# A change to a kernel

A Trainium2 kernel in raw Bass. Each change is traced through the code before it is run; then its result is given, and at the end why.

## The inputs

From the reference program:

~~~python
kernel_name = 'mk_gps_d2_gnn_r16_c71a63'
~~~

The reference program's inputs, by name, type and shape:

~~~text
x: float32 [625, 512]
src: int32 [20000]
dst: int32 [20000]
edge_weight: float32 [20000]
L0_gnn_weight: float32 [512, 512]
L0_mix_Wq: float32 [512, 512]
L0_mix_bq: float32 [512]
L0_mix_Wk: float32 [512, 512]
L0_mix_bk: float32 [512]
L0_mix_Wv: float32 [512, 512]
L0_mix_bv: float32 [512]
L0_mix_Wp: float32 [512, 512]
L0_mix_bp: float32 [512]
L0_ffn_ln1_g: float32 [512]
L0_ffn_ln1_b: float32 [512]
L0_ffn_Wq: float32 [512, 512]
L0_ffn_bq: float32 [512]
L0_ffn_Wk: float32 [512, 512]
L0_ffn_bk: float32 [512]
L0_ffn_Wv: float32 [512, 512]
L0_ffn_bv: float32 [512]
L0_ffn_Wo: float32 [512, 512]
L0_ffn_bo: float32 [512]
L0_ffn_gate_W: float32 [512, 8]
L0_ffn_gate_b: float32 [8]
L0_ffn_W1: float32 [8, 512, 2048]
L0_ffn_b1: float32 [8, 2048]
L0_ffn_W2: float32 [8, 2048, 512]
L0_ffn_b2: float32 [8, 512]
L1_gnn_Wq: float32 [2, 512, 512]
L1_gnn_bq: float32 [2, 512]
L1_gnn_Wk: float32 [2, 512, 512]
L1_gnn_Wv: float32 [2, 512, 512]
L1_gnn_Wo: float32 [2, 512, 512]
L1_gnn_bo: float32 [2, 512]
L1_gnn_W1: float32 [2, 128, 512]
L1_gnn_b1: float32 [2, 128]
L1_gnn_W2: float32 [2, 512, 128]
L1_gnn_b2: float32 [2, 512]
L1_gnn_g1: float32 [2, 512]
L1_gnn_beta1: float32 [2, 512]
L1_gnn_g2: float32 [2, 512]
L1_gnn_beta2: float32 [2, 512]
L1_gnn_ln_g: float32 [512]
L1_gnn_ln_b: float32 [512]
L1_mix_qkv_weight: float32 [1536, 512]
L1_mix_proj_weight: float32 [512, 512]
L1_mix_proj_bias: float32 [512]
L1_ffn_Wg: float32 [512, 8]
L1_ffn_W1: float32 [8, 512, 128]
L1_ffn_b1: float32 [8, 128]
L1_ffn_W2: float32 [8, 128, 512]
L1_ffn_b2: float32 [8, 512]
~~~

## The kernel

This version passes the check below. Parts that the changes do not touch are left out, as marked.

~~~python
from contextlib import ExitStack
import concourse.bass as bass
from concourse import mybir
F32 = mybir.dt.float32
BF16 = mybir.dt.bfloat16
FP16 = mybir.dt.float16
I32 = mybir.dt.int32
U32 = mybir.dt.uint32
F32R = mybir.dt.float32r
ALU = mybir.AluOpType
ACT = mybir.ActivationFunctionType
AX = mybir.AxisListType.X
N = 625
D = 512
P = 128
KC = D // P
NC = 5
# ... lines 18 to 25 stand in the diff
TT = 64
MAXT = (N + EX * (TT - 1)) // TT
KT = -(-N // TT)
F1 = 128
HD = 64
# ... lines 31 to 38 stand in the diff
COLS = {}
_n = 0
for _name, _w in [("mix_bq", 4), ("ln1_g", 4), ("ln1_b", 4), ("ffn_bq", 4), ("ffn_bk", 4)] + [
        (f"{v}{l}", w) for l in range(2) for v, w in
# ... lines 43 to 45 left out
    _n += _w
NCOL = _n
ROWS = {n: i for i, n in enumerate(
    ["mix_bk", "mix_bv", "mix_bp", "ffn_bv", "ffn_bo", "ln1_g", "ln1_b", "ln_g", "ln_b", "proj_b"])}
# ... lines 50 to 57 stand in the diff
    ("wo1", 8, "v"), ("nv", 5, "a"), ("ffa1", 2, "a"), ("ffb1", 8, "v"), ("nkv", 4, "v"), ("gN", 5, "a"),
    ("no", 10, "v"), ("noT", 5, "a"),
    ("np", 5, "v"), ("zT", 5, "a"), ("gate1", 1, "v"), ("h1a", 4, "v"), ("pb", 4, "a"), ("h1b", 12, "v"),
    ("o1", 5, "v"),
]
UNIT = []
FIRST = {}
COUNT = {s: k for s, k, _ in STAGES}
for _s, _k, _e in STAGES:
    FIRST[_s] = len(UNIT)
    UNIT += [_e[i % len(_e)] for i in range(_k)]
def freed_count(engine, unit):
    return sum(e == engine for e in UNIT[:unit + 1])
def build(nc, ins, out):
    ctx = ExitStack()
    with ctx:
        def sem(name):
            return ctx.enter_context(nc.semaphore(name))
        def sb(name, shape, dt=F32):
            return ctx.enter_context(nc.sbuf_tensor(name, shape, dt))
        xres = sb("xres", [NP, NC, D])
        cnt_adj = sb("cnt_adj", [NP, NC, N])
        ident = sb("ident", [P, P])
        cols = sb("cols", [P, NCOL])
        rows = sb("rows", [NP, len(ROWS), D])
        gate_b = sb("gate_b", [NP, EX])
        onesf = sb("onesf", [P, P])
        upper = sb("upper", [NP, NP])
        twos = sb("twos", [EX, NP])
        b2rows = sb("b2rows", [EX, D])
        gateW = sb("gateW", [P, KC * EX + WMIN])
        gateW1 = sb("gateW1", [P, KC * EX + WMIN])
        ffW1 = sb("ffW1", [P, KC, F1])
# ... lines 91 to 102 stand in the diff
            for d in dims:
                n *= d
            v = arena[0:p, off:off + n]
            if len(dims) == 2:
                return v.rearrange("p (a b) -> p a b", b=dims[1])
            if len(dims) == 3:
                return v.rearrange("p (a b c) -> p a b c", b=dims[1], c=dims[2])
            return v
        o_ring = 8192
        o_T = o_ring + 2 * KC * D
        o_N = o_T + 3 * KC * N
        o_A = o_N + 3 * NC * D
        o_M = o_A + 8500
# ... lines 116 to 125 stand in the diff
                n *= d
# ... lines 127 to 133 stand in the diff
                return v.rearrange("p (a b) -> p a b", b=dims[1])
# ... lines 135 to 151 stand in the diff
        kt = [at(o_A + (2 + i) * N, P, N) for i in range(2)]
        o_v = o_A + 4 * N
        vv = [at(o_v + i * NC * P, NP, NC, P) for i in range(2)]
        o_s = o_v + 2 * NC * P
        Sx = [[at(o_s + (2 * u + h) * N, NP, N) for h in range(2)] for u in range(3)]
        o_p = o_s + 6 * N
        PT = at(o_p, NP, 2 * NC, 2 * NP)
# ... lines 159 to 172 stand in the diff
        xs = at(o_E, TT, D)
        xsT = at(o_E + 1024, P, KC, TT)
        hT = at(o_E + 1280, P, FC, TT)
        hs = at(o_E + 2304, P, FF // 2)
        ys = at(o_E + 3328, P, D // 2)
        eb2 = [at(o_E + 3584 + i * D // 2, P, D // 2) for i in range(2)]
        assert o_E + 3584 + D <= AR
        yg = at(o_N, NP, NC, D)
        l1W1 = at(0, P, KC, EX * F1)
        l1W2 = at(4096, P, EX, D)
        oa[0] = o_A
        pbl = take(NP, 2, NC, P)
        PB = take(P, 2, N)
        hb = take(P, 4, 320)
        h1T = at(o_T + KC * N, P, EX, N)
        psum = ctx.enter_context(nc.psum_tensor("psum", [P, 8 * 512], F32))
        def bank(b, p, w, off=0):
            return psum[0:p, 512 * b + off:512 * b + off + w]
        xs_dram = nc.dram_tensor("token_rows", [(MAXT + 2) * TT, D], F32, kind="Internal").ap()
        ys_dram = nc.dram_tensor("expert_rows", [MAXT * TT, D], F32, kind="Internal").ap()
        unit_full, freed_a, freed_v = sem("unit_full"), sem("freed_a"), sem("freed_v")
        ld_edges, ld_x, ld_const = sem("ld_edges"), sem("ld_x"), sem("ld_const")
# ... lines 195 to 213 stand in the diff
                "wq", "wk", "wv", "proj", "qk", "vc", "tail", "score", "max", "exp", "sum", "prob", "pT", "pTc",
                "av", "ctx")})
        gates_ready, slots_ready, scattered, zero_rows = (
            sem("gates_ready"), sem("slots_ready"), sem("scattered"), sem("zero_rows"))
        gathered = [sem(f"gathered{c}") for c in range(NC)]
        M = {n: sem(f"moe_{n}") for n in (
            "first0", "first1", "second0", "second1", "xs", "xsT", "xsTv", "h", "hs", "hT", "ha", "y", "yv",
            "st", "done")}
        p_top, pb_l = sem("p_top"), sem("pb_l")
        gl_in, gl_out = sem("gl_in"), sem("gl_out")
        h_in, h_g = sem("h_in"), sem("h_g")
        l1w, b2w = sem("l1w"), sem("b2w")
        x_done, stored = sem("x_done"), sem("stored")
        def full(eng, stage, i):
            eng.wait_ge(unit_full, FIRST[stage] + i % COUNT[stage] + 1)
        def stage_out(eng, stage, upto=None):
            last = FIRST[stage] + (COUNT[stage] if upto is None else upto) - 1
            for e, s in (("a", freed_a), ("v", freed_v)):
                if e in UNIT[FIRST[stage]:last + 1]:
                    eng.wait_ge(s, freed_count(e, last))
        def unit_bank(stage, i):
            return (FIRST[stage] + i) % 8
# ... lines 236 to 242 left out
        def _(sp):
            sp.dma_start(srci, ins["src"]).then_inc(ld_edges, 16)
            sp.dma_start(dsti, ins["dst"]).then_inc(ld_edges, 16)
            sp.dma_start(wgt, ins["edge_w"]).then_inc(ld_edges, 16)
            sp.dma_start(xres[:], ins["x"]).then_inc(ld_x, 16)
# ... lines 248 to 253 stand in the diff
            sp.dma_start(gateW[:, 0:KC * EX], ins["gateW"]).then_inc(ld_const, 16)
            sp.dma_start(gateW1[:, 0:KC * EX], ins["gateW1"]).then_inc(ld_const, 16)
            def ring_load(n):
                full(sp, RING[n - 2][1], -1)
                sp.dma_start(ring[n % 2], ins[RING[n][0]]).then_inc(ld_ring[n % 2], 16)
            def attention_loads(a, name, between=lambda: None):
# ... lines 260 to 265 left out
                    if i:
                        sp.wait_ge(s["proj"], 6 * (i - 1) + 6)
                    sp.dma_start(aw[:, 2:3], ins[name][i][:, 2:3]).then_inc(s["wv"], 16)
                load(0)
# ... lines 270 to 282 stand in the diff
            def second_weights(buf, expert):
                sp.dma_start(EW2[buf], ins["moeW2"][expert]).then_inc(M[f"second{buf}"], 16)
                for q in range(2):
# ... lines 286 to 288 left out
            full(sp, "ao", -1)
            second_weights(0, 0)
            full(sp, "gate0", -1)
# ... lines 292 to 295 left out
            with sp.Fori(0, EX // 2 - 1) as i:
                for buf in range(2):
                    end = sp.value_load(tiles[0:1, 1, bass.ds(i * 2 + (buf + 1), 1)], min_val=1, max_val=MAXT)
                    sp.wait_ge(M["h"], end * 2)
                    first_weights(buf, i * 2 + (buf + 2))
                    sp.wait_ge(M["yv"], end + 1)
# ... lines 302 to 317 left out
            full(sp, "ffb0", -1)
            ff_loads(1)
            stage_out(sp, "ffa0")
            stage_out(sp, "ffb0")
            attention_loads(2, "att2")
            for n in range(11, 12):
                ring_load(n)
            sp.wait_ge(x_done, NC)
            sp.dma_start(out, xres[:]).then_inc(stored, 16)
# ... lines 327 to 358 stand in the diff
                full(pool, "tT", c)
                pool.tensor_tensor(N3[:, c, :], N3[:, c, :], row("ln1_g"), ALU.mult).then_inc(token_rows, 1)
            for c in range(NC):
                pool.wait_ge(token_rows, c + 1)
                pool.tensor_tensor(N3[:, c, :], N3[:, c, :], row("ln1_b"), ALU.add).then_inc(token_rows, 1)
            pool.wait_ge(token_rows, 2 * NC)
            pool.wait_ge(zero_rows, 16 * (2 * MAXT + 1))
            pool.wait_ge(M["st"], 16)
# ... lines 367 to 376 left out
            with pool.Fori(0, total_tiles) as g:
                pool.wait_ge(M["xsT"], g + 2)
                pool.dma_start(xs, xs_dram[bass.ds((g + 2) * TT, TT), :]).then_inc(M["xs"], 16)
                pool.wait_ge(M["yv"], g + 2)
                for q in range(2):
                    pool.dma_start(ys_dram[bass.ds(g * TT, TT), q * (D // 2):(q + 1) * (D // 2)],
                                   ys[q * TT:(q + 1) * TT, :]).then_inc(M["st"], 16)
            pool.wait_ge(M["st"], total_tiles * 32 + 16)
            pool.wait_ge(M["xs"], total_tiles * 16 + 32)
            pool.wait_ge(M["yv"], total_tiles + 1)
            pool.nop().then_inc(M["done"], 1)
            for c in range(NC):
                pool.indirect_dma_start(
                    out=yg[:, c, :], out_offset=None, in_=ys_dram,
                    in_offset=bass.IndirectOffsetOnAxis(ap=idx[:, c:c + 1], axis=0)).then_inc(gathered[c], 16)
            pool.wait_ge(ln_out, 4 * NC)
            for n, name in enumerate(["ln_b", "proj_b"]):
                for c in range(NC):
                    if n:
                        pool.wait_ge(x_biased, c + 1)
                    pool.tensor_tensor(xres[:, c, :], xres[:, c, :], row(name), ALU.add).then_inc(x_biased, 1)
# ... lines 398 to 400 left out
        def _(pe):
            def take_bank(stage, i):
                n = FIRST[stage] + i
                if n >= 8:
                    e = UNIT[n - 8]
                    pe.wait_ge(freed_a if e == "a" else freed_v, freed_count(e, n - 8))
                return n % 8
            def rows_to_cols(stage, src, ready):
                for c in range(NC):
# ... lines 410 to 413 left out
                    mm.then_inc(unit_full, 1)
            def ring_ready(n):
                pe.wait_ge(ld_ring[n % 2], 16 * (n // 2 + 1))
            def product_rows(stage, srcT, n):
                ring_ready(n)
                for c in range(NC):
                    b = take_bank(stage, c)
                    for k in range(KC):
# ... lines 422 to 487 stand in the diff
                for m in range(KC):
                    b = take_bank(stage, m)
                    for c in range(NC):
                        pe.matmul(bank(b, P, P), kr[:, c, m * P:(m + 1) * P], vr[:, c, m * P:(m + 1) * P],
                                  start=(c == 0), stop=(c == NC - 1))
                    for c in range(NC):
                        mm = pe.matmul(bank(b, P, WMIN, P), kr[:, c, m * P:(m + 1) * P], onesf[0:NP, 0:WMIN],
                                       start=(c == 0), stop=(c == NC - 1))
                    mm.then_inc(unit_full, 1)
            def query_products(stage, qT, w):
                for c in range(NC):
                    for h in range(2):
# ... lines 500 to 503 left out
                        mm.then_inc(unit_full, 1)
# ... lines 505 to 515 left out
            def attention(a, srcT):
# ... lines 517 to 560 left out
                def turned(u):
# ... lines 562 to 635 left out
            with pe.Fori(0, EX // 2) as i:
                for par in range(2):
                    k = pe.value_load(tiles[0:1, 0, bass.ds(i * 2 + par, 1)], min_val=1, max_val=KT)
                    b0 = pe.value_load(tiles[0:1, 1, bass.ds(i * 2 + par, 1)], min_val=0, max_val=MAXT - 1)
# ... lines 640 to 722 left out
            for w in range(2):
                for h in range(2):
# ... lines 725 to 728 left out
                    mm.then_inc(unit_full, 1)
            hidden("h1b", COUNT["h1a"])
            for c in range(NC):
# ... lines 732 to 738 left out
                pe.matmul(bank(b, NP, D), twos[:], b2rows[:], start=False, stop=True).then_inc(unit_full, 1)
        @block.scalar
        def _(act):
            def chunk_view(b):
                return bank(b, P, KC * NP).rearrange("p (k n) -> p k n", k=KC)
            def cols_out(stage, dst):
                for c in range(NC):
                    full(act, stage, c)
                    act.activation(dst[:, :, c * NP:(c + 1) * NP], chunk_view(unit_bank(stage, c)),
                                   ACT.Copy).then_inc(freed_a, 1)
            def rows_out(stage, dst, func=ACT.Copy):
                for c in range(NC):
                    full(act, stage, c)
                    act.activation(dst[:, c, :], bank(unit_bank(stage, c), NP, D), func).then_inc(freed_a, 1)
            def deviation(n):
# ... lines 754 to 791 stand in the diff
            def attention(a, bk):
                s = A[a]
                def projected(i, n):
                    act.wait_ge(s["proj"], 6 * i + n + 1)
                    o, w = HALF[n // 2]
                    src = bank(6 + n % 2, P, w)
                    if n in (0, 3):
                        act.activation(qt[i % 2][:, o:o + w], src, ACT.Identity, bias=nbq[:, i + a * KC:i + a * KC + 1],
                                       scale=-ASCALE).then_inc(s["qk"], 1)
                    elif bk:
                        act.activation(kt[i % 2][:, o:o + w], src, ACT.Identity, bias=col(bk, i)).then_inc(s["qk"], 1)
                    else:
                        act.activation(kt[i % 2][:, o:o + w], src, ACT.Copy).then_inc(s["qk"], 1)
# ... lines 805 to 810 left out
                def turned_out(u):
                    if u >= 2:
                        act.wait_ge(s["av"], u - 1)
                    for h in range(2):
                        act.wait_ge(s["pT"], 3 * u + h + 1)
                        act.activation(PT[:, u % 2 * NC:u % 2 * NC + 4, h * NP:(h + 1) * NP],
                                       bank(3 + h, NP, 4 * NP).rearrange("p (j n) -> p j n", j=4),
                                       ACT.Copy).then_inc(s["pTc"], 1)
                    act.wait_ge(s["pT"], 3 * u + 3)
                    act.activation(PT[:, u % 2 * NC + 4, :], bank(5, NP, 2 * NP), ACT.Copy).then_inc(s["pTc"], 1)
# ... lines 821 to 849 left out
            with act.Fori(0, EX) as e:
                k = act.value_load(tiles[0:1, 0, bass.ds(e, 1)], min_val=1, max_val=KT)
                b0 = act.value_load(tiles[0:1, 1, bass.ds(e, 1)], min_val=0, max_val=MAXT - 1)
                with act.Fori(0, k) as j:
                    g = b0 + j
                    act.wait_ge(M["y"], g + 1)
                    for b in range(2):
                        act.wait_ge(M["hT"], g * 2 + b + 1)
                        for j4 in range(4):
                            for q in range(2):
                                f = q * (FC // 2) + b * 4 + j4
                                done = act.activation(hT[:, f, :], bank(2 + b, P, TT, P * j4 + TT * q),
# ... lines 862 to 894 left out
            for w in range(2):
                for h, (o, n) in enumerate([(0, 4 * NP), (4 * NP, NP)]):
                    full(act, "pb", 2 * w + h)
                    act.activation(PB[:, w, o:o + n], bank(unit_bank("pb", 2 * w + h), P, n), ACT.Copy).then_inc(freed_a, 1)
# ... lines 899 to 905 left out
        def _(ve):
            done = [0]
            def link(ins_):
                done[0] += 1
                ins_.then_inc(dve, 1)
                ve.wait_ge(dve, done[0])
            def chunk_stats(src, c):
                return ve.bn_stats(small[0:NP, 6 * c:6 * c + 6], src[:, c, :])
            def layer_norm(n, src, dst, stats=True):
# ... lines 915 to 921 left out
                mv = small[0:NP, 50:60].rearrange("p (c t) -> p c t", t=2)
                ve.tensor_scalar(small[0:NP, 30:35], mv[:, :, 1], EPS, None, ALU.add).then_inc(ln_var, 1)
                ve.wait_ge(ln_sd, n + 1)
                link(ve.reciprocal(small[0:NP, 60:65], small[0:NP, 40:45]))
                for c in range(NC):
                    i_ = ve.tensor_scalar(dst[:, c, :], src[:, c, :], mv[:, c, 0:1], small[0:NP, 60 + c:61 + c],
# ... lines 928 to 992 stand in the diff
                o, w = HALF[h]
                full(ve, "mq", n)
                b = unit_bank("mq", n)
                ve.tensor_scalar(fm[:, 0, 0:w], bank(b, P, w), col("mix_bq", m), 0.0, ALU.add, ALU.min).then_inc(fm_min, 1)
                link(ve.tensor_scalar(fm[:, 2, 0:w], bank(b, P, w), col("mix_bq", m), 1.0, ALU.add, ALU.add))
                ve.wait_ge(fm_exp, n + 1)
# ... lines 999 to 1004 stand in the diff
                ve.tensor_scalar(fm[0:NP, 0, :], fm[0:NP, 2, :], 0.0, None, ALU.min).then_inc(fm_min, 1)
                ve.wait_ge(fm_exp, 8 + c + 1)
                ve.scalar_tensor_tensor(N1[:, c, :], fm[0:NP, 2, :], 1.0, fm[0:NP, 1, :], ALU.add,
                                        ALU.max).then_inc(freed_v, 1)
                ve.wait_ge(freed_v, freed_count("v", FIRST["mk"] + c))
            for c in range(NC):
                full(ve, "mv", c)
                ve.tensor_tensor(N3[:, c, :], bank(unit_bank("mv", c), NP, D), row("mix_bv"), ALU.add).then_inc(freed_v, 1)
            def diagonal_blocks(stage, hd, turn):
                ve.wait_ge(bd_zero, turn)
                for m in range(KC):
# ... lines 1016 to 1021 left out
                    i_.then_inc(freed_v, 1)
# ... lines 1023 to 1189 left out
            with ve.Fori(0, EX // 2) as i:
                for par in range(2):
                    k = ve.value_load(tiles[0:1, 0, bass.ds(i * 2 + par, 1)], min_val=1, max_val=KT)
                    b0 = ve.value_load(tiles[0:1, 1, bass.ds(i * 2 + par, 1)], min_val=0, max_val=MAXT - 1)
# ... lines 1194 to 1209 left out
            def batch_norm(n, g, beta):
# ... lines 1211 to 1217 left out
                mv = small[:, 460:468].rearrange("p (m t) -> p m t", t=2)
# ... lines 1219 to 1337 left out
~~~

## The check

Each version is built for the chip and then run in the instruction-level simulator with its race detector on. The run must end, and the outputs must be finite and agree with the reference within bounds. A version can fail by a data race, a semaphore race, a deadlock, NaN or inf, wrong values, a read of memory that it has not written, or a refusal by the build. The simulator fills memory that was never written with NaN and refuses most reads of bytes that still belong to an earlier tile. The race detector takes semaphore waits and drains, with what follows from them, as order. Queue order serves between TensorE's matmuls and transposes, except in the row-tile case below; on another engine it does not order a compute instruction's write after an earlier compute instruction's read, whatever the distance. It also counts as data races, when nothing orders them, two engines on one PSUM bank and 32-partition quadrant, reads included; two matmuls from different row tiles of one tiling mode into one bank and quadrant; and two Pool instructions in which different Q7 cores both read or both write the same 16 partitions, the cores being counted from each operand's start partition. A wait on an engine's compute instruction covers its earlier compute instructions. Most reads of SBUF or PSUM bytes last written under another tensor's name are refused, padding included.

## Change 1, to the kernel above

~~~diff
--- before.py
+++ after.py
@@ -18,8 +18,11 @@
 NP = N // NC
 EDGES = 20000
 ET = EDGES // NP
-GT = 4
-EG = ET // GT
+GT = 3
+TP = ET + GT - 1
+DW = 32
+NW = -(-N // DW)
+SW = N + GT
 EX = 8
 FF = 2048
 FC = FF // P
@@ -31,8 +34,6 @@
 PAIRS = D // (2 * HD)
 ASCALE = HD ** -0.5
 HALF = [(0, 312), (312, 313)]
-EVEN = [(0, 312), (312, 314)]
-WIDE = [(0, 512), (512, 113)]
 WMIN = 64
 NO_EDGE = 1.0e30
 EPS = 1e-5
@@ -50,8 +51,8 @@
 RING = [("gnnW", "hp"), ("mixWq", "mq"), ("mixWk", "mk"), ("mixWv", "mv"), ("mixWp", "mp"), ("ffnWo", "ao"),
         ("gnnWo0", "wo0"), ("m1k", "nk"), ("m1q", "nq"), ("gnnWo1", "wo1"), ("m1v", "nv"), ("m1p", "np")]
 STAGES = [
-    ("xnT0", 5, "a"), ("hp", 5, "a"), ("WT", 10, "av"), ("agg", 5, "v"),
-    ("mq", 8, "v"), ("mk", 5, "v"), ("mv", 5, "v"), ("mkv", 4, "v"), ("mo", 10, "v"), ("moT", 5, "a"),
+    ("xnT0", 5, "a"), ("hp", 5, "a"), ("mq", 8, "v"), ("cntR", 10, "v"), ("agg", 5, "v"),
+    ("mk", 5, "v"), ("mv", 5, "v"), ("mkv", 4, "v"), ("mo", 10, "v"), ("moT", 5, "a"),
     ("mp", 5, "v"), ("yT", 5, "a"), ("ao", 5, "v"), ("tT", 5, "a"), ("gate0", 1, "v"), ("rank", 1, "v"),
     ("xnT1", 5, "a"),
     ("wo0", 8, "v"), ("nk", 5, "a"), ("ffa0", 2, "a"), ("ffb0", 8, "v"), ("nq", 8, "a"),
@@ -91,12 +92,9 @@
         ffW2 = sb("ffW2", [P, D])
         small = sb("small", [P, 688])
         idx = sb("idx", [NP, NC], U32)
-        bounds = sb("bounds", [1, 2, EX], I32)
         tiles = sb("tiles", [1, 3, EX], I32)
-        AR = 8192 + 30901
-        with nc.sbuf_tensor("one_dst", [NP, GT, 3, P], F32R) as one_dst_r, \
-                nc.sbuf_tensor("one_src", [NP, GT, N + 1], F32R) as one_src_r:
-            pass
+        EW1_SIZE = KC * FF
+        AR = EW1_SIZE + 30901
         arena = sb("arena", [P, AR])
         def at(off, p, *dims):
             n = 1
@@ -116,10 +114,14 @@
         ring = [at(o_ring + i * KC * D, P, KC, D) for i in range(2)]
         T1, T2, T3 = [at(o_T + i * KC * N, P, KC, N) for i in range(3)]
         N1, N2, N3 = [at(o_N + i * NC * D, NP, NC, D) for i in range(3)]
-        Wrows = at(o_M, NP, NC, N)
-        assert o_M + NC * N <= AR
-        WT = at(o_T + KC * N, NP, NC, N)
-        oa = [o_A]
+        WT = at(o_N + 2 * NC * D, NP, NC, N)
+        o_D = o_N + 2 * NC * D + NC * N + 3
+        assert o_D + TP * 2 * DW <= AR
+        hot_dst = arena[0:NP, o_D:o_D + TP * 2 * DW].bitcast(BF16)
+        hot_dst4 = hot_dst.rearrange("p (t v d) -> p t v d", v=4, d=DW)
+        o_cnt = EW1_SIZE - NC * N
+        cntT = at(o_cnt, NP, NC, N)
+        oa = [0]
         def take(p, *dims, dt=F32):
             n = 1
             for d in dims:
@@ -127,7 +129,7 @@
             w = n if dt in (F32, I32) else (n + 1) // 2
             v = arena[0:p, oa[0]:oa[0] + w]
             oa[0] += w
-            assert oa[0] <= o_M
+            assert oa[0] <= AR
             if dt != F32:
                 v = v.bitcast(dt)[:, 0:n]
             if len(dims) == 2:
@@ -135,17 +137,27 @@
             if len(dims) == 3:
                 return v.rearrange("p (a b c) -> p a b c", b=dims[1], c=dims[2])
             return v
+        one_src = take(NP, GT, SW, dt=BF16)
         srci, dsti = take(NP, ET, dt=I32), take(NP, ET, dt=I32)
         wgt = take(NP, ET)
-        srcf, dstf, dstr = take(NP, ET), take(NP, ET), take(NP, NC, ET)
-        wpart = take(NP, 2, ET)
-        ind, ind2 = take(NP, NC, ET), take(NP, NC, ET)
-        iota_src, iota_dst = take(NP, N + 1, dt=FP16), take(NP, NP + 1, dt=BF16)
+        win_i, low_i = take(NP, ET, dt=I32), take(NP, ET, dt=I32)
+        win, srcf, key = take(NP, ET), take(NP, ET), take(NP, TP)
+        w_hi, w_mid, w_rest = take(NP, ET), take(NP, ET), take(NP, ET)
+        low = take(NP, TP, dt=FP16)
+        w_part = take(NP, 3, TP, dt=BF16)
+        iota_src, iota_dst = take(NP, SW + 1, dt=FP16), take(NP, DW, dt=FP16)
+        iota_w = take(ET // 2, NW)
+        iota_t = take(NW, 2, ET)
         zero_bf = take(NP, P, dt=BF16)
         zero_rows_sb = take(TT, D)
-        iota_g = take(1, 2, EG)
-        g_cnt, g_a, g_b = [take(1, NC, EG) for i in range(3)]
-        g_lo, g_hi, g_n = [take(1, NC) for i in range(3)]
+        t_lo, t_hi = take(ET // 2, 2), take(ET // 2, 2)
+        t_in = take(ET // 2, 2, NW)
+        w_scan = take(NW, ET)
+        w_end = take(NW, 8)
+        w_cols = take(NW, 3)
+        n_i = take(NW, 2, dt=I32)
+        bounds = take(1, 3, WMIN, dt=I32)
+        assert oa[0] <= o_cnt
         aw = at(AR - 3 * KC * P, P, 3, KC * P).rearrange("p w (k n) -> p w k n", n=P)
         oa[0] = o_A
         qt = [at(o_A + i * N, P, N) for i in range(2)]
@@ -159,14 +171,14 @@
         assert o_p + 4 * NC * NP <= AR - 3 * KC * P
         lnc = [at(o_M + i * N, NP, N) for i in range(2)]
         zero_col = ident[0:NP, P - 1:P]
-        oa[0] = o_A
+        oa[0] = o_A + 640
         fm = take(P, 4, D)
         bd = take(P, KC, 132)
         mz = take(NP, 2, 8)
         Q2 = at(o_N + NC * D, P, KC, N)
         N4 = at(o_M, NP, NC, D)
         hid = at(o_A, P, N)
-        GN = at(o_A + 3000, NP, NC, D)
+        GN = at(o_A + 3600, NP, NC, D)
         EW1 = [at(0, P, KC, FF), at(o_ring + 8192, P, KC, FF)]
         EW2 = [at(o_ring, P, FC, D), at(o_ring + 16384, P, FC, D)]
         o_E = o_ring + 3 * 8192
@@ -195,19 +207,20 @@
         ld_ring = [sem(f"ld_ring{i}") for i in range(2)]
         ld_ff = sem("ld_ff")
         consts = sem("consts")
-        dve, actc = sem("dve"), sem("actc")
+        dve = sem("dve")
         ln_var, ln_sd, ln_out = sem("ln_var"), sem("ln_sd"), sem("ln_out")
         bn_var, bn_sd, bn_out = sem("bn_var"), sem("bn_sd"), sem("bn_out")
-        range_full, range_ready, chunk_ind = sem("range_full"), sem("range_ready"), sem("chunk_ind")
-        hot_ready = [sem(f"hot_ready{c}") for c in range(NC)]
-        hot_free = [sem(f"hot_free{c}") for c in range(NC)]
-        hot_plain = [sem(f"hot_plain{c}") for c in range(NC)]
-        hot_scaled = [sem(f"hot_scaled{c}") for c in range(NC)]
-        adj_full, adj_out = sem("adj_full"), sem("adj_out")
+        win_ready, win_turned = sem("win_ready"), sem("win_turned")
+        range_in, range_turned = sem("range_in"), sem("range_turned")
+        range_cols, range_rows, range_ready = sem("range_cols"), sem("range_rows"), sem("range_ready")
+        dst_one, dst_parts = sem("dst_one"), sem("dst_parts")
+        hot_ready, hot_free = sem("hot_ready"), sem("hot_free")
+        win_full, wt_out, cnt_out = sem("win_full"), sem("wt_out"), sem("cnt_out")
         fm_min, fm_exp = sem("fm_min"), sem("fm_exp")
         bd_zero = sem("bd_zero")
         token_rows, x_biased = sem("token_rows"), sem("x_biased")
-        mask_max, mask_ln, nbq_ready = sem("mask_max"), sem("mask_ln"), sem("nbq_ready")
+        mask_max, mask_ln, mask_out = sem("mask_max"), sem("mask_ln"), sem("mask_out")
+        nbq_ready = sem("nbq_ready")
         A = []
         for a in range(3):
             A.append({n: sem(f"att{a}_{n}") for n in (
@@ -248,6 +261,7 @@
             sp.dma_start(ring[0], ins["gnnW"]).then_inc(ld_ring[0], 16)
             sp.dma_start(ring[1], ins["mixWq"]).then_inc(ld_ring[1], 16)
             sp.dma_start(cols[:], ins["cols"]).then_inc(ld_const, 16)
+            sp.wait_ge(ld_x, 16)
             sp.dma_start(rows[:], ins["rows"].partition_broadcast(NP)).then_inc(ld_const, 16)
             sp.dma_start(gate_b[:], ins["gate_b"].partition_broadcast(NP)).then_inc(ld_const, 16)
             sp.dma_start(b2rows[:], ins["l1_b2"]).then_inc(ld_const, 16)
@@ -270,13 +284,16 @@
                 between()
                 for i in range(1, PAIRS):
                     load(i)
-            sp.wait_ge(adj_full, NC)
+            full(sp, "cntR", -1)
+            stage_out(sp, "cntR")
+            sp.wait_ge(zero_rows, 16 * (2 * MAXT + 1))
+            sp.wait_ge(M["st"], 16)
             sp.dma_start(EW1[0], ins["moeW1"][0]).then_inc(M["first0"], 16)
             for n in range(2, 6):
                 ring_load(n)
-            full(sp, "WT", -1)
-            sp.wait_ge(zero_rows, 16 * (2 * MAXT + 1))
-            sp.wait_ge(M["st"], 16)
+            full(sp, "cntR", -1)
+            sp.wait_ge(mask_ln, NC)
+            sp.wait_ge(mask_out, NC)
             attention_loads(0, "att0")
             def first_weights(buf, expert):
                 sp.dma_start(EW1[buf], ins["moeW1"][expert]).then_inc(M[f"first{buf}"], 16)
@@ -327,32 +344,38 @@
             sp.wait_ge(stored, 16)
         @block.gpsimd
         def _(pool):
-            pool.iota(iota_src[:, :], [[1, N + 1]], base=0, channel_multiplier=0,
-                      allow_small_or_imprecise_dtypes=True).then_inc(consts, 1)
-            pool.iota(iota_dst[:, 0:NP], [[1, NP]], base=0, channel_multiplier=0,
-                      allow_small_or_imprecise_dtypes=True).then_inc(consts, 1)
-            pool.iota(iota_g[:, 0, :], [[1, EG]], base=1, channel_multiplier=0,
-                      allow_small_or_imprecise_dtypes=True).then_inc(consts, 1)
-            pool.iota(iota_g[:, 1, :], [[-1, EG]], base=EG, channel_multiplier=0,
-                      allow_small_or_imprecise_dtypes=True).then_inc(consts, 1)
+            pool.memset(ident[:], 0.0).then_inc(consts, 1)
             pool.memset(onesf[:], 1.0).then_inc(consts, 1)
-            pool.memset(zero_bf, 0.0).then_inc(consts, 1)
-            pool.memset(twos[:], 2.0).then_inc(consts, 1)
-            pool.memset(ident[:], 0.0).then_inc(consts, 1)
-            pool.memset(zero_rows_sb, 0.0).then_inc(consts, 1)
-            pool.memset(gateW[:, KC * EX:], 0.0).then_inc(consts, 1)
-            pool.memset(gateW1[:, KC * EX:], 0.0).then_inc(consts, 1)
-            pool.wait_ge(consts, 11)
+            pool.wait_ge(consts, 2)
             pool.affine_select(out=ident[:], in_=ident[:], compare_op=ALU.not_equal, fill=1.0, base=0,
                                pattern=[[-1, P]], channel_multiplier=1).then_inc(consts, 1)
             pool.affine_select(out=upper[:], in_=onesf[0:NP, 0:NP], compare_op=ALU.is_gt, fill=0.0, base=0,
                                pattern=[[1, NP]], channel_multiplier=-1).then_inc(consts, 1)
+            pool.iota(iota_w[:, :], [[1, NW]], base=0, channel_multiplier=0,
+                      allow_small_or_imprecise_dtypes=True).then_inc(consts, 1)
+            pool.iota(iota_t[:, 0, :], [[1, ET]], base=1, channel_multiplier=0,
+                      allow_small_or_imprecise_dtypes=True).then_inc(consts, 1)
+            pool.iota(iota_t[:, 1, :], [[-1, ET]], base=ET, channel_multiplier=0,
+                      allow_small_or_imprecise_dtypes=True).then_inc(consts, 1)
+            pool.iota(iota_dst[:, :], [[1, DW]], base=0, channel_multiplier=0,
+                      allow_small_or_imprecise_dtypes=True).then_inc(consts, 1)
+            pool.iota(iota_src[:, :], [[1, SW + 1]], base=0, channel_multiplier=0,
+                      allow_small_or_imprecise_dtypes=True).then_inc(consts, 1)
+            pool.memset(zero_bf, 0.0).then_inc(consts, 1)
+            pool.memset(twos[:], 2.0).then_inc(consts, 1)
+            pool.memset(gateW[:, KC * EX:], 0.0).then_inc(consts, 1)
+            pool.memset(gateW1[:, KC * EX:], 0.0).then_inc(consts, 1)
+            pool.memset(zero_rows_sb, 0.0).then_inc(consts, 1)
+            pool.wait_ge(dst_one, 1)
+            pool.tensor_tensor(hot_dst4[:, :, 2, :], hot_dst4[:, :, 3, :],
+                               w_part[:, 2, :].unsqueeze(2).to_broadcast([NP, TP, DW]), ALU.mult).then_inc(dst_parts, 1)
+            pool.wait_ge(consts, 14)
             for t in range(MAXT + 2):
                 pool.dma_start(xs_dram[t * TT:(t + 1) * TT, :], zero_rows_sb).then_inc(
                     zero_rows if t <= MAXT else M["st"], 16)
                 if t < MAXT:
                     pool.dma_start(ys_dram[t * TT:(t + 1) * TT, :], zero_rows_sb).then_inc(zero_rows, 16)
-            pool.wait_ge(adj_out, 4 * NC)
+            pool.wait_ge(win_full, NW)
             pool.memset(bd[:, :, :], 0.0).then_inc(bd_zero, 1)
             pool.wait_ge(ld_const, 16 * 6)
             for c in range(NC):
@@ -422,66 +445,88 @@
                         mm = pe.matmul(bank(b, NP, D), srcT[:, k, c * NP:(c + 1) * NP], ring[n % 2][:, k, :],
                                        start=(k == 0), stop=(k == KC - 1))
                     mm.then_inc(unit_full, 1)
-            def product_cols(stage, srcT, n):
+            def product_cols(stage, srcT, n, also=lambda unit: None):
                 ring_ready(n)
                 for m in range(KC):
                     for h, (o, w) in enumerate(HALF):
                         b = take_bank(stage, 2 * m + h)
+                        also(FIRST[stage] + 2 * m + h)
                         for k in range(KC):
                             mm = pe.matmul(bank(b, P, w), ring[n % 2][:, k, m * P:(m + 1) * P],
                                            srcT[:, k, o:o + w], start=(k == 0), stop=(k == KC - 1))
                         mm.then_inc(unit_full, 1)
-            pe.wait_ge(consts, 13)
-            pe.wait_ge(chunk_ind, 1)
-            for h in range(2):
-                pe.matmul(bank(h, 1, 400), onesf[0:NP, 0:1],
-                          ind2.rearrange("p c t -> p (c t)")[:, 400 * h:400 * h + 400],
-                          start=True, stop=True).then_inc(range_full, 1)
+            pe.wait_ge(consts, 14)
+            pe.wait_ge(win_ready, 1)
+            for s in range(2):
+                mm = pe.transpose(bank(7, ET // 2, NP, NP * s), win[:, s * (ET // 2):(s + 1) * (ET // 2)],
+                                  ident[0:NP, 0:NP])
+            mm.then_inc(win_turned, 1)
+            pe.wait_ge(range_in, 1)
+            for s in range(2):
+                mm = pe.transpose(bank(6, NW, ET // 2, (ET // 2) * s), t_in[:, s, :], ident[0:ET // 2, 0:ET // 2])
+            mm.then_inc(range_turned, 1)
+            pe.wait_ge(range_cols, 1)
+            for v, spread in enumerate((ident, ident, upper)):
+                mm = pe.matmul(bank(5, 1, WMIN, WMIN * v), w_cols[:, min(v, 1):min(v, 1) + 1], spread[0:NW, 0:WMIN],
+                               start=True, stop=True)
+            mm.then_inc(range_rows, 1)
             pe.wait_ge(range_ready, 1)
-            for c in range(NC):
-                k = pe.value_load(bounds[0:1, 1, c:c + 1], min_val=1, max_val=EG)
-                b0 = 4 * (c % 2)
-                if c >= 2:
-                    pe.wait_ge(adj_out, 4 * (c - 1))
-                for q in range(4):
-                    w = EVEN[q % 2][1]
-                    mm = pe.matmul(bank(b0 + q, NP, w), zero_bf[:, 0:NP], iota_src[:, 0:w],
-                                   start=True, stop=False, skip_group_check=True)
-                    mm.then_inc(hot_free[c], 1)
-                with pe.Fori(0, k) as j:
-                    for s in range(GT):
-                        pe.wait_ge(hot_ready[c], j * GT + s + 1)
-                        pe.wait_ge(hot_scaled[c], j * GT + s + 1)
-                        for v in range(3):
-                            for h, (o, w) in enumerate(EVEN):
-                                mm = pe.matmul(bank(b0 + (2 if v == 2 else 0) + h, NP, w), one_dst_r[:, s, v, 0:NP],
-                                               one_src_r[:, s, o:o + w], start=False, stop=False,
-                                               skip_group_check=True)
-                        mm.then_inc(hot_free[c], 1)
-                for q in range(4):
-                    w = EVEN[q % 2][1]
-                    mm = pe.matmul(bank(b0 + q, NP, w), zero_bf[:, 0:NP], iota_src[:, 0:w],
-                                   start=False, stop=True, skip_group_check=True)
-                mm.then_inc(adj_full, 1)
-            pe.wait_ge(adj_out, 4 * NC)
             rows_to_cols("xnT0", N1, lambda c: pe.wait_ge(ln_out, c + 1))
             stage_out(pe, "xnT0")
             product_rows("hp", T1, 0)
-            for s in range(NC):
-                for h in range(2):
-                    b = take_bank("WT", 2 * s + h)
-                    for c in (range(4) if h == 0 else [4]):
-                        mm = pe.transpose(bank(b, NP, NP, NP * (c % 4)), Wrows[:, c, s * NP:(s + 1) * NP],
-                                          ident[0:NP, 0:NP])
-                    mm.then_inc(unit_full, 1)
-            stage_out(pe, "WT")
+            def tile_range(w):
+                return (pe.value_load(bounds[0:1, 0, w:w + 1], min_val=0, max_val=ET - 1),
+                        pe.value_load(bounds[0:1, 1, w:w + 1], min_val=1, max_val=-(-ET // GT)),
+                        pe.value_load(bounds[0:1, 2, w:w + 1], min_val=0, max_val=NW * -(-ET // GT)))
+            def window_banks(w):
+                return 512 * (2 * (w % 4))
+            pe.wait_ge(dst_one, 1)
+            pe.wait_ge(dst_parts, 3)
+            stage_out(pe, "hp")
+            ahead = tile_range(0)
+            for w in range(NW):
+                first, k, before = ahead
+                o = window_banks(w)
+                if w >= 4:
+                    pe.wait_ge(cnt_out, w - 3)
+                for q in range(2):
+                    mm = pe.matmul(psum[:, o + 512 * q:o + 512 * q + WMIN], zero_bf[:, :], iota_src[:, 0:WMIN],
+                                   start=True, stop=False, skip_group_check=True)
+                if w == 0:
+                    mm.then_inc(hot_free, GT)
+                if w + 1 < NW:
+                    ahead = tile_range(w + 1)
+                with pe.Fori(0, k) as j:
+                    for s in range(GT):
+                        e = nc.s_assert_within(first + j * GT + s, 0, TP - 1,
+                                               skip_runtime_bounds_check_because="a window's tiles end below TP")
+                        pe.wait_ge(hot_ready, (before + j) * GT + s + 1)
+                        for c in range(NC):
+                            mm = pe.matmul(psum[:, o + c * P:o + (c + 1) * P], one_src[:, s, c * NP:c * NP + P],
+                                           hot_dst[:, bass.ds(e * P, P)], start=False, stop=False,
+                                           skip_group_check=True)
+                        mm.then_inc(hot_free, 1)
+                for q in range(2):
+                    mm = pe.matmul(psum[:, o + 512 * q:o + 512 * q + WMIN], zero_bf[:, :], iota_src[:, 0:WMIN],
+                                   start=False, stop=True, skip_group_check=True)
+                mm.then_inc(win_full, 1)
+            def window_out(unit):
+                w = NW - 4 + (unit % 8) // 2
+                pe.wait_ge(cnt_out, w + 1)
+            product_cols("mq", T1, 1, window_out)
+            for c in range(NC):
+                b = take_bank("cntR", 2 * c)
+                take_bank("cntR", 2 * c + 1)
+                for s in range(NC):
+                    mm = pe.transpose(psum[0:NP, 512 * b + 12 + NP * s:512 * b + 12 + NP * (s + 1)],
+                                      cntT[:, s, c * NP:(c + 1) * NP], ident[0:NP, 0:NP])
+                mm.then_inc(unit_full, 2)
             for c in range(NC):
                 b = take_bank("agg", c)
                 for s in range(NC):
                     mm = pe.matmul(bank(b, NP, D), WT[:, s, c * NP:(c + 1) * NP], N2[:, s, :],
                                    start=(s == 0), stop=(s == NC - 1))
                 mm.then_inc(unit_full, 1)
-            product_cols("mq", T1, 1)
             product_rows("mk", T1, 2)
             product_rows("mv", T1, 3)
             def key_values(stage, kr, vr):
@@ -754,38 +799,24 @@
                 act.wait_ge(ln_var, n + 1)
                 act.activation(small[0:NP, 40:45], small[0:NP, 30:35], ACT.Sqrt).then_inc(ln_sd, 1)
             deviation(0)
-            act.wait_ge(range_ready, 1)
-            for c in range(NC):
-                first = act.value_load(bounds[0:1, 0, c:c + 1], min_val=0, max_val=EG - 1)
-                k = act.value_load(bounds[0:1, 1, c:c + 1], min_val=1, max_val=EG)
-                with act.Fori(0, k) as j:
-                    g = nc.s_assert_within(first + j, 0, EG - 1,
-                                           skip_runtime_bounds_check_because="a chunk's groups end below EG")
-                    for s in range(GT):
-                        act.wait_ge(hot_plain[c], j * GT + s + 1)
-                        e = bass.ds(g * GT + s, 1)
-                        for v in range(2):
-                            done = act.activation(one_dst_r[:, s, v, 0:NP], one_dst_r[:, s, 2, 0:NP], ACT.Copy,
-                                                  scale=wpart[:, v, e])
-                        done.then_inc(hot_scaled[c], 1)
-                act.wait_ge(adj_full, c + 1)
-                b0 = 4 * (c % 2)
-                for q in range(4):
-                    o, w = HALF[q % 2]
-                    dst = (Wrows if q < 2 else cnt_adj)[:, c, o:o + w]
-                    act.activation(dst, bank(b0 + q, NP, w), ACT.Copy).then_inc(adj_out, 1)
             cols_out("xnT0", T1)
             rows_out("hp", N2)
-            for s in range(NC):
-                full(act, "WT", 2 * s)
-                act.activation(WT[:, s, 0:4 * NP], bank(unit_bank("WT", 2 * s), NP, 4 * NP), ACT.Copy).then_inc(freed_a, 1)
+            for w in range(NW):
+                act.wait_ge(wt_out, w + 1)
+                o, n = 512 * (2 * (w % 4)), min(DW, N - DW * w)
+                act.activation(cntT[:, :, DW * w:DW * w + n],
+                               psum[0:NP, o:o + NC * P].rearrange("p (c v d) -> p c v d", v=4, d=DW)[:, :, 3, 0:n],
+                               ACT.Copy).then_inc(cnt_out, 1)
+            def feature_exps(units):
+                for n in units:
+                    act.wait_ge(fm_min, n + 1)
+                    p, w = (P, HALF[n % 2][1]) if n < 8 else (NP, D)
+                    act.activation(fm[0:p, 1, 0:w], fm[0:p, 0, 0:w], ACT.Exp).then_inc(fm_exp, 1)
+            feature_exps(range(8))
             for c in range(NC):
                 act.wait_ge(mask_max, c + 1)
                 act.activation(lnc[c % 2], lnc[c % 2], ACT.Ln).then_inc(mask_ln, 1)
-            for n in range(8 + NC):
-                act.wait_ge(fm_min, n + 1)
-                p, w = (P, HALF[n % 2][1]) if n < 8 else (NP, D)
-                act.activation(fm[0:p, 1, 0:w], fm[0:p, 0, 0:w], ACT.Exp).then_inc(fm_exp, 1)
+            feature_exps(range(8, 8 + NC))
             cols_out("moT", T3)
             deviation(1)
             cols_out("yT", T1)
@@ -928,65 +959,79 @@
                                           ALU.subtract, ALU.mult)
                     i_.then_inc(ln_out, 1)
             ve.wait_ge(ld_edges, 48)
-            link(ve.tensor_copy(srcf, srci))
-            link(ve.tensor_copy(dstf, dsti))
-            for c in range(NC):
-                link(ve.tensor_scalar(dstr[:, c, :], dstf, float(-NP * c), None, ALU.add))
-            link(ve.tensor_scalar(ind, dstr, 0.0, None, ALU.is_ge))
-            ve.scalar_tensor_tensor(ind2, dstr, float(NP), ind, ALU.is_lt, ALU.mult).then_inc(chunk_ind, 1)
-            link(ve.tensor_scalar(wpart[:, 0].bitcast(I32), wgt.bitcast(I32), -4096, None, ALU.bitwise_and))
-            link(ve.tensor_tensor(wpart[:, 1], wgt, wpart[:, 0], ALU.subtract))
+            ve.tensor_scalar(low_i, dsti, DW - 1, None, ALU.bitwise_and)
+            ve.tensor_copy(srcf, srci)
+            ve.tensor_scalar(w_hi.bitcast(I32), wgt.bitcast(I32), -65536, None, ALU.bitwise_and)
+            ve.memset(key[:, ET:TP], -1.0)
+            ve.memset(low[:, ET:TP], 0.0)
+            ve.memset(w_part[:, :, ET:TP], 0.0)
+            link(ve.tensor_scalar(win_i, dsti, DW.bit_length() - 1, None, ALU.logical_shift_right))
+            ve.tensor_copy(win, win_i).then_inc(win_ready, 1)
+            ve.wait_ge(win_ready, 1)
+            ve.tensor_copy(low[:, 0:ET], low_i)
+            ve.tensor_copy(w_part[:, 0, 0:ET], w_hi)
+            ve.scalar_tensor_tensor(key[:, 0:ET], win, 1024.0, srcf, ALU.mult, ALU.add)
+            link(ve.tensor_tensor(w_rest, wgt, w_hi, ALU.subtract))
+            link(ve.tensor_scalar(w_mid.bitcast(I32), w_rest.bitcast(I32), -65536, None, ALU.bitwise_and))
+            ve.tensor_copy(w_part[:, 1, 0:ET], w_mid)
+            ve.tensor_tensor(w_part[:, 2, 0:ET], w_rest, w_mid, ALU.subtract)
+            ve.wait_ge(consts, 14)
+            ve.wait_ge(win_turned, 1)
+            turned = bank(7, ET // 2, 2 * NP).rearrange("p (s n) -> p s n", s=2)
+            ve.tensor_reduce(t_lo, turned, AX, ALU.min)
+            link(ve.tensor_reduce(t_hi, turned, AX, ALU.max))
+            for s in range(2):
+                i_ = ve.tensor_scalar(t_in[:, s, :], iota_w, t_lo[:, s:s + 1], None, ALU.is_ge)
+            link(i_)
+            for s in range(2):
+                i_ = ve.scalar_tensor_tensor(t_in[:, s, :], iota_w, t_hi[:, s:s + 1], t_in[:, s, :], ALU.is_le, ALU.mult)
+            i_.then_inc(range_in, 1)
+            ve.tensor_tensor(hot_dst4[:, :, 3, :], low.unsqueeze(2).to_broadcast([NP, TP, DW]),
+                             iota_dst.unsqueeze(1).to_broadcast([NP, TP, DW]), ALU.is_equal).then_inc(dst_one, 1)
+            ve.wait_ge(range_turned, 1)
+            for v in range(2):
+                link(ve.tensor_tensor(w_scan, bank(6, NW, ET), iota_t[:, v, :], ALU.mult))
+                link(ve.tensor_reduce(w_end[:, v:v + 1], w_scan, AX, ALU.max))
+            link(ve.tensor_scalar(w_end[:, 2:3], w_end[:, 1:2], -1.0, float(ET), ALU.mult, ALU.add))
+            link(ve.tensor_scalar(w_cols[:, 0:1], w_end[:, 2:3], float(ET - 1), None, ALU.min))
+            link(ve.tensor_tensor(w_end[:, 3:4], w_end[:, 0:1], w_cols[:, 0:1], ALU.subtract))
+            link(ve.tensor_scalar(w_end[:, 4:5], w_end[:, 3:4], 1.0, float(GT - 1), ALU.max, ALU.add))
+            link(ve.tensor_scalar(n_i[:, 0:1], w_end[:, 4:5], float(65536 // GT + 1), None, ALU.mult))
+            link(ve.tensor_scalar(n_i[:, 1:2], n_i[:, 0:1], 16, None, ALU.logical_shift_right))
+            ve.tensor_copy(w_cols[:, 1:2], n_i[:, 1:2]).then_inc(range_cols, 1)
+            ve.wait_ge(range_rows, 1)
+            ve.tensor_copy(bounds, bank(5, 1, 3 * WMIN).rearrange("p (v w) -> p v w", v=3)).then_inc(range_ready, 1)
             ve.wait_ge(ld_x, 16)
             layer_norm(0, xres, N1)
-            ve.wait_ge(range_full, 2)
-            ve.wait_ge(consts, 13)
-            flat = g_cnt.rearrange("p c g -> p (c g)")
-            for h in range(2):
-                w = NC * EG // 2
-                link(ve.tensor_reduce(flat[:, w * h:w * h + w],
-                                      bank(h, 1, 400).rearrange("p (g t) -> p g t", t=GT), AX, ALU.add))
-            link(ve.tensor_scalar(g_cnt, g_cnt, 0.5, None, ALU.is_gt))
-            ve.tensor_tensor(g_a, g_cnt, iota_g[:, 0, :].unsqueeze(1).to_broadcast([1, NC, EG]), ALU.mult)
-            link(ve.tensor_tensor(g_b, g_cnt, iota_g[:, 1, :].unsqueeze(1).to_broadcast([1, NC, EG]), ALU.mult))
-            ve.tensor_reduce(g_hi, g_a, AX, ALU.max)
-            link(ve.tensor_reduce(g_lo, g_b, AX, ALU.max))
-            link(ve.tensor_scalar(g_n, g_lo, -1.0, float(EG), ALU.mult, ALU.add))
-            link(ve.tensor_scalar(g_lo, g_n, float(EG - 1), None, ALU.min))
-            link(ve.tensor_tensor(g_n, g_hi, g_lo, ALU.subtract))
-            link(ve.tensor_scalar(g_hi, g_n, 1.0, None, ALU.max))
-            link(ve.tensor_copy(bounds[:, 0, 0:NC], g_lo))
-            ve.tensor_copy(bounds[:, 1, 0:NC], g_hi).then_inc(range_ready, 1)
+            ve.wait_ge(dst_one, 1)
+            for v in range(2):
+                ve.tensor_tensor(hot_dst4[:, :, v, :], hot_dst4[:, :, 3, :],
+                                 w_part[:, v, :].unsqueeze(2).to_broadcast([NP, TP, DW]), ALU.mult).then_inc(dst_parts, 1)
+            def tile_range(w):
+                return (ve.value_load(bounds[0:1, 0, w:w + 1], min_val=0, max_val=ET - 1),
+                        ve.value_load(bounds[0:1, 1, w:w + 1], min_val=1, max_val=-(-ET // GT)),
+                        ve.value_load(bounds[0:1, 2, w:w + 1], min_val=0, max_val=NW * -(-ET // GT)))
+            def window_sums(w):
+                ve.wait_ge(win_full, w + 1)
+                o, n = 512 * (2 * (w % 4)), min(DW, N - DW * w)
+                parts = psum[0:NP, o:o + NC * P].rearrange("p (c v d) -> p c d v", v=4, d=DW)
+                ve.tensor_reduce(WT[:, :, DW * w:DW * w + n], parts[:, :, 0:n, 0:3], AX, ALU.add).then_inc(wt_out, 1)
             ve.wait_ge(range_ready, 1)
-            for c in range(NC):
-                first = ve.value_load(bounds[0:1, 0, c:c + 1], min_val=0, max_val=EG - 1)
-                k = ve.value_load(bounds[0:1, 1, c:c + 1], min_val=1, max_val=EG)
+            ahead = tile_range(0)
+            for w in range(NW):
+                first, k, before = ahead
+                if w + 1 < NW:
+                    ahead = tile_range(w + 1)
                 with ve.Fori(0, k) as j:
-                    g = nc.s_assert_within(first + j, 0, EG - 1,
-                                           skip_runtime_bounds_check_because="a chunk's groups end below EG")
                     for s in range(GT):
-                        ve.wait_ge(hot_free[c], j * GT + s + 1)
-                        e = bass.ds(g * GT + s, 1)
-                        ve.tensor_scalar(one_dst_r[:, s, 2, 0:NP], iota_dst[:, 0:NP], dstr[:, c, e], None,
-                                         ALU.is_equal).then_inc(hot_plain[c], 1)
-                        ve.tensor_scalar(one_src_r[:, s, :], iota_src[:, :], srcf[:, e], None,
-                                         ALU.is_equal).then_inc(hot_ready[c], 1)
-            for s in range(NC):
-                full(ve, "WT", 2 * s + 1)
-                ve.tensor_copy(WT[:, s, 4 * NP:N], bank(unit_bank("WT", 2 * s + 1), NP, NP)).then_inc(freed_v, 1)
-            def mask_count(c):
-                ve.tensor_scalar(lnc[c % 2], cnt_adj[:, c, :], 1.0, None, ALU.max).then_inc(mask_max, 1)
-            mask_count(0)
-            for c in range(NC):
-                if c + 1 < NC:
-                    mask_count(c + 1)
-                link(ve.tensor_scalar(cnt_adj[:, c, :], cnt_adj[:, c, :], 0.5, NO_EDGE, ALU.is_lt, ALU.mult))
-                ve.wait_ge(mask_ln, c + 1)
-                link(ve.tensor_tensor(cnt_adj[:, c, :], cnt_adj[:, c, :], lnc[c % 2], ALU.subtract))
-            for c in range(NC):
-                full(ve, "agg", c)
-                i_ = ve.scalar_tensor_tensor(xres[:, c, :], bank(unit_bank("agg", c), NP, D), 0.0, xres[:, c, :],
-                                             ALU.max, ALU.add)
-                i_.then_inc(freed_v, 1)
+                        e = nc.s_assert_within(first + j * GT + s, 0, TP - 1,
+                                               skip_runtime_bounds_check_because="a window's tiles end below TP")
+                        ve.wait_ge(hot_free, (before + j) * GT + s + 1)
+                        ve.tensor_scalar(one_src[:, s, :], iota_src[:, 0:SW], float(1024 * w), key[:, bass.ds(e, 1)],
+                                         ALU.add, ALU.is_equal).then_inc(hot_ready, 1)
+                if w:
+                    window_sums(w - 1)
+            window_sums(NW - 1)
             ve.wait_ge(ld_const, 16 * 6)
             for n in range(8):
                 m, h = divmod(n, 2)
@@ -999,6 +1044,25 @@
                 i_ = ve.tensor_tensor(T2[:, m, o:o + w], fm[:, 2, 0:w], fm[:, 1, 0:w], ALU.max)
                 i_.then_inc(freed_v, 1)
                 ve.wait_ge(freed_v, freed_count("v", FIRST["mq"] + n))
+            def mask_count(c):
+                full(ve, "cntR", 2 * c + 1)
+                o = 512 * unit_bank("cntR", 2 * c) + 12
+                ve.tensor_scalar(lnc[c % 2], psum[0:NP, o:o + N], 1.0, None, ALU.max).then_inc(mask_max, 1)
+                ve.tensor_scalar(cnt_adj[:, c, :], psum[0:NP, o:o + N], 0.5, NO_EDGE, ALU.is_lt,
+                                 ALU.mult).then_inc(freed_v, 2)
+            mask_count(0)
+            for c in range(NC):
+                if c + 1 < NC:
+                    mask_count(c + 1)
+                ve.wait_ge(mask_ln, c + 1)
+                ve.wait_ge(freed_v, freed_count("v", FIRST["cntR"] + 2 * c + 1))
+                ve.tensor_tensor(cnt_adj[:, c, :], cnt_adj[:, c, :], lnc[c % 2], ALU.subtract).then_inc(mask_out, 1)
+                ve.wait_ge(mask_out, c + 1)
+            for c in range(NC):
+                full(ve, "agg", c)
+                i_ = ve.scalar_tensor_tensor(xres[:, c, :], bank(unit_bank("agg", c), NP, D), 0.0, xres[:, c, :],
+                                             ALU.max, ALU.add)
+                i_.then_inc(freed_v, 1)
             for c in range(NC):
                 full(ve, "mk", c)
                 link(ve.tensor_tensor(fm[0:NP, 2, :], bank(unit_bank("mk", c), NP, D), row("mix_bk"), ALU.add))
~~~

### Trace

1. The diff, in order.
- Constants: GT 4→3, TP=200+2=202 (ET=20000/125=160, so TP=162), DW=32, NW=20, SW=628; EVEN and WIDE go.
- STAGES: WT leaves, mq moves up, cntR (10, v) enters.
- SBUF: `bounds` moves into the arena; the f32r tensors `one_dst`, `one_src` go.
- Arena: WT at o_N+2·NC·D, `hot_dst` at o_D, cntT at EW1_SIZE−3125, edge scratch from offset 0; fm/bd/mz and GN shift.
- Semaphores: window and range names replace the chunk names.
- SP: a wait on ld_x; EW1 and ring loads gated by cntR; att0 gated by mask_ln and mask_out.
- Pool: iotas and memsets reordered (14 consts), one product into `hot_dst4`.
- PE: transposes for ranges, 20 window loops, cntR, agg.
- ACT: cntT copies, exps split.
- DVE: ranges, one-hots, window sums, masks.

2. Space. o_ring=8192, o_T=12288, o_N=12288+7500=19788, o_A=27468, o_M=35968, AR=39093. WT starts 19788+5120=24908, takes 3125 to 28033; o_D=28036. `hot_dst` takes 162·64=10368 words, ending 38404 ≤39093. Its byte start is 4-aligned. In bf16 the free size is 162·128, indexed `e*P`: consistent. o_cnt=8192−3125=5067.

3. Scratch from 0: one_src 3·628/2=942; srci, dsti, wgt 480→1422; win_i, low_i 320→1742; win, srcf 320, key 162→2224; three w's 480→2704; low 81→2785; w_part 3·162/2=243→3028; iota_src 629→315→3343; iota_dst 16→3359; iota_w 20→3379; iota_t 320→3699; zero_bf 63 (P=128 gives 64)→3763; zero_rows_sb 512→4275; t_lo, t_hi 4→4279; t_in 40→4319; w_scan 160→4479; w_end 8, w_cols 3, n_i 2→4492; bounds 192→4684 ≤5067. It fits.

4. `take` for iota_src: n=629, w=315, `bitcast(dt)[:, 0:n]` is right. The f32 arena bitcast keeps one tensor name, and everything is written under `arena`.

5. Window matmul operand shapes: stationary `one_src[:, s, c*NP:c*NP+P]`, c=4: 500..628 =SW. Moving `hot_dst[:, e*P..]` 128 wide. Output psum[:, o+c·128], c=0..4: 640 columns over two banks, 512 per bank, so c=4 falls in the second. No crossing. Output partitions 0–127, of which 125–127 are overlap and unused. Opening matmuls clear each bank over WMIN=64 columns for partitions 0–127: `first_mm` clears the whole bank's bits. Columns 64 onward are then overwritten at the first accumulate; the loop runs k≥1, so all 640 columns are written. The second bank's columns 128–511 are not read: o+NC·P ends at 640.

6. Closing matmul without start adds zero_bf times iota: zero. zero_bf [125,128] bf16 with fp16 iota_src: mixing two 16-bit types; the old code used the same pair.

7. Weights split: w_hi by mask −65536 is bf16 exact; w_mid likewise; w_rest−w_mid fits 8 bits. Count column is v=3. In `hot_dst4`, v=0,1 come from DVE and v=2 from Pool, each waiting `dst_one`. dst_parts reaches 3, and PE waits 3. Does Pool see w_part[2]? It is written before dst_one on DVE, and a wait covers earlier instructions. DVE's own reads of w_part[0] and [1]: several link waits follow.

8. DVE read-after-write order. `low_i`, `srcf`, `w_hi` and the memsets precede the link on win_i, so they are covered. `win_ready` is waited before reading win. `key`, `low` tails were covered. `w_rest` is linked; `w_mid` is linked. w_part pieces precede link(t_hi). `link(i_)` covers both t_in. t_lo is covered by link(t_hi). Closed.

9. Does `tensor_scalar` with fp32 input 65536//3+1=21846 and an i32 output suit? m in 3..162 gives at most 162·21846=3539052 <2^24, exact. Shift 16: m=162 gives 54.0018→54; m=3 gives 1.00003→1; m=5 gives 1.67→1. Ceiling is right: (n+2)//3. The upper product `upper[0:20, 0:64]` keeps column>row, thus exclusive prefix sums of the k column; `w_cols[:, min(v,1)]` picks 0,1,1. First = min(ET−tmax,159). Step: iota_t[1] is ET−t, so max gives ET−first: right. iota_t[0] is t+1, so the max is the end. Empty window: end 0, first 160→159, n=−159→1, k=1. Right.

10. PE transposes: win halves [125,80] into bank 7 [80,125], second at column 125; t_in [80,20] into bank 6 [20,80]. `ident` with fp32. range_rows: w_cols[20,1] against spread[0:20,0:64], output [1,64]. All good. Reads of psum bank 7 by DVE wait win_turned. PE next touches bank 7 in the windows after `range_ready`, though hp/xnT0 use banks 0–4 and 5–7,0,1. xnT0 waits for `range_ready` via PE, which DVE posts after its reads. Closed.

11. Does the sort key match? `key`=win·1024+src; test iota+1024w equals key, output fp32 compare; iota_src fp16 exact up to 628. Key padding −1 never matches. iota 625–627 against src<625: zero. Values up to 19·1024+627=20083, exact. Correct even for unsorted edges, as tiles cover the window's t-range: e up to first+3k−1 ≤159+2=161=TP−1. Good.

12. hot_free/hot_ready. PE adds 3 at w=0 on its start matmul, then 1 per tile. DVE tile number T (0-based) waits T+1: T=0..2 pass, T=3 needs tile 0 finished. Slot s=T mod 3. Before is in k units, so the numbering is continuous. PE waits hot_ready T+1. Right. DVE write after write to the slot three tiles later: ordered through PE. The DVE first slots write one_src; nothing else is there.

13. window_sums(w−1) sits after window w's tile loop on DVE; PE at w waits cnt_out w−3, i.e. window w−4 done. DVE in window w needs hot_free from PE at tiles of w, which needs cnt_out w−3, from wt_out w−3, i.e. window_sums(w−4), done in iteration w−3. No cycle. ACT waits wt_out before reading the same bank, and PE runs the other banks: no collision. DVE's read finishes before wt_out fires.

14. stage_out("hp") on PE: the windows reuse banks 0–7 after ACT evacuates hp. xnT0 units 0–4, hp 5–9; mq 10–17; FIRST mq=10→bank 2. window_out(unit): unit 10 → unit%8=2 →w=16+1=17, banks 2,3: right. But take_bank needs n−8=2: freed_a satisfied. Units 16,17: banks 0,1 →w=16. All eight banks get covered.

15. cntR units 18–27, bank 2: pairs (2,3),(4,5),(6,7),(0,1),(2,3). Text at offset 12+125s: s=4 spans 512..637, and 12+500=512: exactly at the boundary; s=3 spans 387–512. Nothing crosses. DVE reads 625 across two banks. take_bank for units 18–25 waits freed_v for mq 10–17. Units 26,27 wait for freed_v of 18,19. freed_v increments 2. `mm.then_inc(unit_full,2)`: full for 2c+1. Right. cntT reads on PE: ordered after ACT's cnt_out 20 through window_out (max w=19 in the mq stage, all four awaited). WT reads in agg by PE: wt_out before ACT cnt_out; covered. N2 by hp stage_out. cntT holds src-chunks on partitions with dst free, and transposes produce [dst, src]: cnt_adj[dst, c, src], as before.

16. Overlaps. WT 24908–28033 lies on N3 and the start of o_A. N3=o_N+5120=24908..27468: written by DVE in mv, after agg? mv writes wait `full("mv",c)`, after agg on PE, in order. fm moves to 27468+640=28108, ending 30156, overlapping hot_dst (28036+). DVE writes fm after window_sums(19), so win_full 20: PE's reads done. bd 30156.. memset by Pool after win_full NW. mz 30684. Pool's read of hot_dst is finished, and DVE's too. Pool's own hot write is followed by PE's waits. N4 at o_M 35968–38528, GN 31068–33628; hid at o_A. lnc at o_M 35968–37218: DVE writes after windows; PE read hot_dst until 38404, done. N4 use is later.

17. Exps for mq 0–7 precede mask Ln on ACT, and DVE order matches: mq loop, then mask, then mk. Does `mask_count(c+1)` overwrite lnc[(c+1)%2] while the subtract for c−1 read it? mask_out wait covers. mask_count(1) to lnc[1]: fine. freed_v wait in the c loop covers the cnt_adj write.

18. Could freed_v counts be awaited from DVE order? STAGES order: mq(8), cntR(10), agg(5), mk, matching the DVE order. ACT units freed_a: xnT0, hp, then moT. Fine.

19. SP: `EW1[0]` covers 0–8192 after cntR stage_out: cntT read (unit_full) and zero rows done, scratch readers done. zero_rows wait plus M["st"]≥16. Edge scratch from 0: all DVE/PE reads precede cntR. ring loads: RING n=2 waits full("hp"), ring[0]; n=3 waits mq. Ring[1] at 10240–12288, outside the scratch. ring_load(4) waits mk, 5 waits mv; the DVE mk progress does not need SP's later loads. att0 loads at AR−1536=37557 overlap hot_dst/lnc end 37218: lnc is outside, hot_dst finished. The ld_const wait moved after ld_x is harmless: `rows` etc. on SP later need nothing from it.

20. xnT0's T1 at 12288–14788 and T2, N1, N2 are clear of scratch. Does zero_rows_sb memset land before the DMAs? consts 14: 2+2+5+5=14. Yes. Pool: ident memset then affine_select waits 2. `upper` reads onesf, same wait. Pool memsets overlap no bytes. Pool multiply waits dst_one and needs DVE work, which waits consts 14: these were all posted before that Pool wait. PE waits consts 14 too. No cycle: DVE dst_one does not need PE's windows, though win_turned comes from PE.

21. Engine legality: bitwise_and on i32, shift on i32 n_i written with fp multiplication; `bounds` i32 from PSUM fp32 copy. w_part f32→bf16 writes. PE value_load of 3 registers, with lookahead of 6 per engine; whether registers run out is not shown. `tensor_reduce` on a 4-D strided PSUM view: partitions plus c, d, v fits three free dims.

22. Weighing. The riskiest new access is the window bank reuse, closed by `pe.wait_ge(cnt_out, w - 3)` and by `window_out`. Left-out later consumers of fm/GN offsets remain unseen. No fault follows from the printed lines, so a pass is forecast.

Verdict before the run: it passes the check (chance of passing: 73 in 100).

### Result

The version passed the check. It also gave the right result on a Trainium2 chip.

## Why change 1 passed

A near version failed with a data race:

~~~text
PsumBankConflict: PSUM bank conflict (core 0): DVE READ(psum) and the earlier Activation READ(psum) both use PSUM bank 0, partitions 0-31, and nothing orders them: the earlier instruction is Activation instruction #12 and engine DVE is only synchronized with Activation instructions through #11.
Prior Instruction I-6450 : ACT Activation wait:S[win_full]>=1 out=[dt.float32@arena_set+5067:[[39093, 125], [625, 5], [1, 32]]] in=[dt.float32@psum_set+96:[[4096, 125], [128, 5], [1, 32]], 0, 1, 0] func=ActivationFunctionType.Copy  update:S[cnt_out]++1
[cut]
~~~

From that version to this one:

~~~diff
--- before.py
+++ after.py
@@ -179,5 +179,5 @@
         N4 = at(o_M, NP, NC, D)
         hid = at(o_A, P, N)
-        GN = at(o_A + 3000, NP, NC, D)
+        GN = at(o_A + 3600, NP, NC, D)
         EW1 = [at(0, P, KC, FF), at(o_ring + 8192, P, KC, FF)]
         EW2 = [at(o_ring, P, FC, D), at(o_ring + 16384, P, FC, D)]
@@ -489,5 +489,4 @@
                 o = window_banks(w)
                 if w >= 4:
-                    pe.wait_ge(wt_out, w - 3)
                     pe.wait_ge(cnt_out, w - 3)
                 for q in range(2):
@@ -514,5 +513,4 @@
             def window_out(unit):
                 w = NW - 4 + (unit % 8) // 2
-                pe.wait_ge(wt_out, w + 1)
                 pe.wait_ge(cnt_out, w + 1)
             product_cols("mq", T1, 1, window_out)
@@ -805,5 +803,5 @@
             rows_out("hp", N2)
             for w in range(NW):
-                act.wait_ge(win_full, w + 1)
+                act.wait_ge(wt_out, w + 1)
                 o, n = 512 * (2 * (w % 4)), min(DW, N - DW * w)
                 act.activation(cntT[:, :, DW * w:DW * w + n],
~~~

The weakest place is one window's PSUM banks, which two engines read: DVE through `ve.tensor_reduce(WT[...], parts[...])` and ACT through its copy of column part 3 into `cntT`. They touch different columns of the same bank, and the check counts two engines on one bank and 32-partition quadrant as a race when nothing orders them, reads included.

`act.wait_ge(wt_out, w + 1)` keeps it right. DVE's reduce increments `wt_out`, so ACT reads only after DVE has finished. DVE in turn waits `win_full`, so PE's closing matmul comes first. PE's single wait on `cnt_out` then covers both readers, before window reuse and in `window_out`.

In the near version ACT waited only `act.wait_ge(win_full, w + 1)`, the same event that releases DVE. The message shows that copy for window 0 (`S[win_full]>=1`, output at 5067) against a DVE read of bank 0. It does not print the DVE instruction, which is likely `window_sums(0)`. PE's separate `wt_out` and `cnt_out` waits there did not order the two readers.

The rule comes from the check's text and the message. The Trainium skill's PSUM page agrees for silicon: ScalarE and VectorE reads of one bank and quadrant together raise `PSUM_COLLISION` with mostly wrong data. The near version on a chip is not run.

The trace in hindsight. The forecast was right. Step 13 decided it: "ACT waits wt_out before reading the same bank".

Step 1, "TP=200+2=202", is false: 160+2=162, as its bracket says. Step 3, "zero_bf 63", is false: 128 bf16 values take 64 words. Step 9, "54.0018", is false: 3539052/65536 is 54.0016, so the shift still gives 54. Step 10, "PE next touches bank 7 in the windows", is false: `hp` unit 7 does. Step 19, "The ld_const wait moved after ld_x", is false: an `ld_x` wait was added before the `rows` load.

The pass settles step 21's doubt over registers and, for this run, step 22's doubt over left-out consumers of fm and GN.

To carry over. A later wait by PE on both readers does not order them against each other.
